# MoE expert stage: PE transposes replaced by Vector 32x32 block transposes over a permuted feature layout, with a DRAM bounce for the gated hidden tile and one more step of pipelining

A Trainium2 kernel in Tile, reviewed for correctness before it was run.

## The reference

~~~python
import numpy as np
import jax
import jax.numpy as jnp
def _softmax(x, axis=-1):
    return jax.nn.softmax(x, axis=axis)
def _gelu(x):
    return jax.nn.gelu(x, approximate=True)
def _silu(x):
    return jax.nn.silu(x)
def _sigmoid(x):
    return jax.nn.sigmoid(x)
def _layernorm(x, axis=-1, eps=1e-05):
    m = jnp.mean(x, axis=axis, keepdims=True)
    v = jnp.var(x, axis=axis, keepdims=True)
    return (x - m) / jnp.sqrt(v + eps)
def _scatter_add(tgt, idx, src, axis=0):
    return tgt.at[idx].add(src)
def _segment_sum(src, seg, n):
    return jax.ops.segment_sum(src, seg, n)
kernel_name = 'mk_xattn_ffn_d1_seqx_r4_17b2b6'
def setup_inputs(seed: int=0):
    np.random.seed(seed)
    _w = jnp.asarray
    def _rec_inputs():
        import jax
        import jax.numpy as jnp
        _rk = jax.random.key(seed)
        x = 7.22e-05 + 1 * jax.random.normal(jax.random.fold_in(_rk, 1), (1, 2048, 256), jnp.float32)
        _lenS = 2048 - jax.random.randint(jax.random.fold_in(_rk, 7), (1,), 0, max(1, 2048 // 4) + 1, jnp.int32)
        _lenS2 = 1601 - jax.random.randint(jax.random.fold_in(_rk, 8), (1,), 0, max(1, 1601 // 4) + 1, jnp.int32)
        _ctx_1024P = jax.random.normal(jax.random.fold_in(_rk, 11), (1, 16, 256), jnp.float32)
        _ctx_1024c = jax.random.dirichlet(jax.random.fold_in(_rk, 511), 0.3 * jnp.ones((16,), jnp.float32), (1, 1601))
        _ctx_1024t = jnp.einsum('bsk,bkd->bsd', _ctx_1024c, _ctx_1024P)
        _ctx_1024t = _ctx_1024t * jax.lax.rsqrt(jnp.mean(jnp.square(_ctx_1024t)) + 1e-12) * 0.953939
        ctx_1024 = 4.13588e-05 + 0.999923 * (_ctx_1024t + 0.3 * jax.random.normal(jax.random.fold_in(_rk, 611), (1, 1601, 256), jnp.float32))
        return (x, ctx_1024)
    x, ctx_1024 = _rec_inputs()
    def _L0_xattn_setup():
        import jax, jax.numpy as jnp
        import numpy as np
        B, S, D, DFF = (4, 512, 256, 1024)
        EPS = 1e-05
        def layernorm(x, gamma, beta):
            mu = jnp.mean(x, axis=-1, keepdims=True)
            var = jnp.var(x, axis=-1, keepdims=True)
            return (x - mu) * jax.lax.rsqrt(var + EPS) * gamma + beta
        def attention(Q, K, V, causal):
            d_k = Q.shape[-1]
            scores = jnp.einsum('bqd,bkd->bqk', Q, K) / jnp.sqrt(jnp.asarray(d_k, Q.dtype))
            if causal:
                q_len, k_len = (scores.shape[-2], scores.shape[-1])
                mask = jnp.tril(jnp.ones((q_len, k_len), dtype=bool))
                scores = jnp.where(mask[None], scores, jnp.asarray(-jnp.inf, scores.dtype))
            w = jax.nn.softmax(scores, axis=-1)
            return jnp.einsum('bqk,bkd->bqd', w, V)
        key = jax.random.key(seed)
        ks = jax.random.split(key, 12)
        sd = 0.02
        return {'y': jax.random.normal(ks[0], (B, S, D), jnp.float32), 'Z': jax.random.normal(ks[1], (B, S, D), jnp.float32), 'w1': jax.random.normal(ks[2], (D, DFF), jnp.float32) * sd, 'b1': jnp.zeros((DFF,), jnp.float32), 'w2': jax.random.normal(ks[3], (DFF, D), jnp.float32) * sd, 'b2': jnp.zeros((D,), jnp.float32), 'g1': jnp.ones((D,), jnp.float32), 'beta1': jnp.zeros((D,), jnp.float32), 'g2': jnp.ones((D,), jnp.float32), 'beta2': jnp.zeros((D,), jnp.float32), 'g3': jnp.ones((D,), jnp.float32), 'beta3': jnp.zeros((D,), jnp.float32)}
    _L0_xattn_all = _L0_xattn_setup()
    _L0_xattn_in = {k: v for k, v in _L0_xattn_all.items() if k in ('w1', 'b1', 'w2', 'b2', 'g1', 'beta1', 'g2', 'beta2', 'g3', 'beta3')}
    del _L0_xattn_all
    def _L0_ffn_setup():
        import jax, jax.numpy as jnp
        import numpy as np
        TOP_K = 2
        key = jax.random.key(seed)
        k0, k1, k2, k3, k4 = jax.random.split(key, 5)
        B, S, H, I, E = (1, 1024, 256, 512, 8)
        hidden_states = jax.random.normal(k0, (B, S, H), dtype=jnp.float32)
        wg = jax.random.normal(k1, (E, H), dtype=jnp.float32) * 0.02
        w1 = jax.random.normal(k2, (E, I, H), dtype=jnp.float32) * 0.02
        w3 = jax.random.normal(k3, (E, I, H), dtype=jnp.float32) * 0.02
        w2 = jax.random.normal(k4, (E, H, I), dtype=jnp.float32) * 0.02
        return {'hidden_states': hidden_states, 'wg': wg, 'w1': w1, 'w3': w3, 'w2': w2}
    _L0_ffn_all = _L0_ffn_setup()
    _L0_ffn_in = {k: v for k, v in _L0_ffn_all.items() if k in ('wg', 'w1', 'w3', 'w2')}
    del _L0_ffn_all
    return {'x': x, 'ctx_1024': ctx_1024, 'L0_xattn_w1': _L0_xattn_in['w1'], 'L0_xattn_b1': _L0_xattn_in['b1'], 'L0_xattn_w2': _L0_xattn_in['w2'], 'L0_xattn_b2': _L0_xattn_in['b2'], 'L0_xattn_g1': _L0_xattn_in['g1'], 'L0_xattn_beta1': _L0_xattn_in['beta1'], 'L0_xattn_g2': _L0_xattn_in['g2'], 'L0_xattn_beta2': _L0_xattn_in['beta2'], 'L0_xattn_g3': _L0_xattn_in['g3'], 'L0_xattn_beta3': _L0_xattn_in['beta3'], 'L0_ffn_wg': _L0_ffn_in['wg'], 'L0_ffn_w1': _L0_ffn_in['w1'], 'L0_ffn_w3': _L0_ffn_in['w3'], 'L0_ffn_w2': _L0_ffn_in['w2']}
def reference(x, ctx_1024, L0_xattn_w1, L0_xattn_b1, L0_xattn_w2, L0_xattn_b2, L0_xattn_g1, L0_xattn_beta1, L0_xattn_g2, L0_xattn_beta2, L0_xattn_g3, L0_xattn_beta3, L0_ffn_wg, L0_ffn_w1, L0_ffn_w3, L0_ffn_w2):
    import jax
    import jax.numpy as jnp
    def _L0_xattn_ref(y, Z, w1, b1, w2, b2, g1, beta1, g2, beta2, g3, beta3):
        import jax, jax.numpy as jnp
        import numpy as np
        B, S, D, DFF = (4, 512, 256, 1024)
        EPS = 1e-05
        def layernorm(x, gamma, beta):
            mu = jnp.mean(x, axis=-1, keepdims=True)
            var = jnp.var(x, axis=-1, keepdims=True)
            return (x - mu) * jax.lax.rsqrt(var + EPS) * gamma + beta
        def attention(Q, K, V, causal):
            d_k = Q.shape[-1]
            scores = jnp.einsum('bqd,bkd->bqk', Q, K) / jnp.sqrt(jnp.asarray(d_k, Q.dtype))
            if causal:
                q_len, k_len = (scores.shape[-2], scores.shape[-1])
                mask = jnp.tril(jnp.ones((q_len, k_len), dtype=bool))
                scores = jnp.where(mask[None], scores, jnp.asarray(-jnp.inf, scores.dtype))
            w = jax.nn.softmax(scores, axis=-1)
            return jnp.einsum('bqk,bkd->bqd', w, V)
        sa = attention(y, y, y, causal=True)
        y = layernorm(y + sa, g1, beta1)
        ca = attention(y, Z, Z, causal=False)
        y = layernorm(y + ca, g2, beta2)
        h = jax.nn.relu(jnp.einsum('bsd,df->bsf', y, w1) + b1)
        ff = jnp.einsum('bsf,fd->bsd', h, w2) + b2
        y = layernorm(y + ff, g3, beta3)
        return y
    def _L0_ffn_ref(hidden_states, wg, w1, w3, w2):
        import jax, jax.numpy as jnp
        import numpy as np
        TOP_K = 2
        orig_shape = hidden_states.shape
        H = orig_shape[-1]
        E = wg.shape[0]
        x = hidden_states.reshape(-1, H)
        router_logits = x @ wg.T
        probs = jax.nn.softmax(router_logits, axis=-1)
        topk_w, topk_idx = jax.lax.top_k(probs, TOP_K)
        topk_w = topk_w / jnp.sum(topk_w, axis=-1, keepdims=True)
        expert_w = jnp.sum(jax.nn.one_hot(topk_idx, E, dtype=x.dtype) * topk_w[..., None], axis=1)
        h1 = jnp.einsum('th,eih->tei', x, w1)
        h3 = jnp.einsum('th,eih->tei', x, w3)
        y = jnp.einsum('tei,ehi->teh', jax.nn.silu(h1) * h3, w2)
        out = jnp.einsum('te,teh->th', expert_w, y)
        return out.reshape(orig_shape)
    x = x + _L0_xattn_ref(_layernorm(x, axis=-1), ctx_1024, L0_xattn_w1, L0_xattn_b1, L0_xattn_w2, L0_xattn_b2, L0_xattn_g1, L0_xattn_beta1, L0_xattn_g2, L0_xattn_beta2, L0_xattn_g3, L0_xattn_beta3)
    x = x + _L0_ffn_ref(_layernorm(x, axis=-1), L0_ffn_wg, L0_ffn_w1, L0_ffn_w3, L0_ffn_w2)
    return x
_drawn_inputs = setup_inputs
def setup_inputs(seed=0):
    import zlib
    import numpy as np
    out = dict(_drawn_inputs(seed))
    spreads = {'L0_xattn_b1': (0.0, 0.362),
     'L0_xattn_b2': (0.0, 0.1),
     'L0_xattn_g1': (1.0, 0.2),
     'L0_xattn_beta1': (0.0, 0.1),
     'L0_xattn_g2': (1.0, 0.2),
     'L0_xattn_beta2': (0.0, 0.1),
     'L0_xattn_g3': (1.0, 0.2),
     'L0_xattn_beta3': (0.0, 0.1)}
    factors = {'L0_ffn_wg': 7.48, 'L0_ffn_w1': 6.58, 'L0_ffn_w3': 6.507, 'L0_ffn_w2': 6.51}
    for name, (base, spread) in spreads.items():
        noise = np.random.default_rng([zlib.crc32(name.encode()), seed]).standard_normal(out[name].shape)
        drawn = base * np.exp(spread * noise) if base else spread * noise
        out[name] = jnp.asarray(drawn.astype(out[name].dtype))
    for name, factor in factors.items():
        out[name] = (out[name] * factor).astype(out[name].dtype)
    return out
~~~

## The kernel before

This version passed the check below.

~~~python
from contextlib import ExitStack
import concourse.bass as bass
import concourse.tile as tile
from concourse import mybir
from concourse.masks import make_identity
from concourse._compat import with_exitstack
F32 = mybir.dt.float32
I32 = mybir.dt.int32
AF = mybir.ActivationFunctionType
ALU = mybir.AluOpType
AX = mybir.AxisListType
EPS = 1e-5
P = 128
@with_exitstack
def xattn_ffn_moe(
    ctx: ExitStack,
    tc: tile.TileContext,
    x: bass.AP,
    z: bass.AP,
    zT: bass.AP,
    w1: bass.AP,
    b1: bass.AP,
    w2: bass.AP,
    b2: bass.AP,
    g1: bass.AP,
    be1: bass.AP,
    g2: bass.AP,
    be2: bass.AP,
    g3: bass.AP,
    be3: bass.AP,
    wgT: bass.AP,
    m1T: bass.AP,
    m3T: bass.AP,
    m2T: bass.AP,
    out: bass.AP,
):
    nc = tc.nc
    S, D = x.shape
    SK = z.shape[0]
    F = w1.shape[1]
    E, _, I = m1T.shape
    NT = S // P
    TB = 512
    NB = S // TB
    TPB = TB // P
    ND = D // P
    NF = F // P
    NI = I // P
    NK = (SK + P - 1) // P
    KFULL = SK // P
    KREST = SK - KFULL * P
    SCALE = 1.0 / float(D) ** 0.5
    NR = NT * P + P
    REG = NR // P
    DUMMY = E * NR
    RW = D + 2
    NA = (2 * (S - TB) - E * (P - 1) + P - 1) // P
    NF_MAX = 2 * S // P
    NBT = NF_MAX - NA
    AHEAD = 3
    MORE = 2
    LATE = 2
    WI, WO = 2 * ND * I, NI * D
    const = ctx.enter_context(tc.tile_pool(name="const", bufs=1))
    rows = ctx.enter_context(tc.tile_pool(name="rows", bufs=1))
    small = ctx.enter_context(tc.tile_pool(name="small", bufs=6))
    work = ctx.enter_context(tc.tile_pool(name="work", bufs=2))
    dram = ctx.enter_context(tc.tile_pool(name="dram", bufs=1, space=bass.MemoryType.DRAM))
    ps_s = ctx.enter_context(tc.tile_pool(name="ps_s", bufs=4, space=bass.MemoryType.PSUM))
    ps_o = ctx.enter_context(tc.tile_pool(name="ps_o", bufs=2, space=bass.MemoryType.PSUM))
    ps_t = ctx.enter_context(tc.tile_pool(name="ps_t", bufs=2, space=bass.MemoryType.PSUM))
    def bank_s(name):
        return ps_s.tile([P, 512], F32, tag="s", name=name)
    def bank_o(name):
        return ps_o.tile([P, 512], F32, tag="o", name=name)
    def bank_t(name):
        return ps_t.tile([P, 512], F32, tag="t", name=name)
    slots = dram.tile([E * NR + P, RW], F32, name="slots")
    acc2 = dram.tile([S + P, D], F32, name="acc2")
    attn = ctx.enter_context(ExitStack())
    zpool = attn.enter_context(tc.tile_pool(name="zpool", bufs=1))
    cp = attn.enter_context(tc.tile_pool(name="cross", bufs=1))
    selfp = attn.enter_context(ExitStack())
    sp = selfp.enter_context(tc.tile_pool(name="selfp", bufs=1))
    xb = [
        sp.tile([P, TPB, D], F32, tag=f"x{b}", name=f"x{b}") for b in range(NB - 1)
    ]
    def load_x(dst, b):
        nc.sync.dma_start(
            dst, x[b * TB : (b + 1) * TB, :].rearrange("(j p) d -> p j d", p=P)
        )
    for j in range(TPB):
        nc.sync.dma_start(xb[0][:, j, :], x[j * P : (j + 1) * P, :])
    for b in range(1, NB - 1):
        load_x(xb[b], b)
    def broadcast(v, name, pool=const):
        t = pool.tile([P, D], F32, tag=name, name=name)
        nc.sync.dma_start(t, v.partition_broadcast(P))
        return t
    g1b, be1b = broadcast(g1, "g1b", sp), broadcast(be1, "be1b", sp)
    zT_sb = zpool.tile([P, ND, SK], F32, tag="zT", name="zT_sb")
    nc.sync.dma_start(zT_sb, zT.rearrange("(c p) k -> p c k", p=P))
    z_sb = zpool.tile([P, NK, D + 1], F32, tag="z", name="z_sb")
    nc.sync.dma_start(
        z_sb[:, :KFULL, :D], z[: KFULL * P, :].rearrange("(k p) d -> p k d", p=P)
    )
    if KREST:
        nc.sync.dma_start(z_sb[:KREST, KFULL, :D], z[KFULL * P :, :])
    g2b, be2b = broadcast(g2, "g2b", zpool), broadcast(be2, "be2b", zpool)
    w1_sb = const.tile([P, ND, F], F32, tag="w1", name="w1_sb")
    nc.sync.dma_start(w1_sb, w1.rearrange("(c p) f -> p c f", p=P))
    b1_sb = const.tile([P, NF], F32, tag="b1", name="b1_sb")
    nc.sync.dma_start(b1_sb, b1)
    w2_sb = const.tile([P, NF, D], F32, tag="w2", name="w2_sb")
    nc.sync.dma_start(w2_sb, w2.rearrange("(c p) d -> p c d", p=P))
    b2b = broadcast(b2, "b2b")
    g3b, be3b = broadcast(g3, "g3b"), broadcast(be3, "be3b")
    wg_sb = const.tile([P, ND, E], F32, tag="wg", name="wg_sb")
    nc.sync.dma_start(wg_sb, wgT.rearrange("(c p) e -> p c e", p=P))
    ident = const.tile([P, P], F32, tag="ident", name="ident")
    make_identity(nc, ident)
    neghalf = const.tile([P, 1], F32, tag="neghalf", name="neghalf")
    nc.gpsimd.memset(neghalf, -0.5)
    def counting(name, shape, pattern, base=0, channel=0, dtype=F32):
        t = const.tile(shape, dtype, tag=name, name=name)
        nc.gpsimd.iota(
            t,
            pattern=pattern,
            base=base,
            channel_multiplier=channel,
            allow_small_or_imprecise_dtypes=True,
        )
        return t
    early = counting("early", [P, E], [[-1, E]], base=E)
    expert = counting("expert", [P, E], [[1, E]])
    region = counting("region", [P, E], [[NR, E]])
    full = counting("full", [P, NT], [[P, NT]], base=P)
    index = counting("index", [P, NF_MAX], [[1, NF_MAX]])
    token = counting("token", [P, NT + 1], [[P, NT + 1]], channel=1, dtype=I32)
    nc.gpsimd.memset(z_sb[:, :, D:], 1.0)
    ones = const.tile([P, P], F32, tag="ones", name="ones")
    nc.gpsimd.memset(ones, 1.0)
    before = const.tile([P, P], F32, tag="before", name="before")
    nc.gpsimd.affine_select(
        before, ones, pattern=[[1, P]], compare_op=ALU.is_gt, fill=0.0, base=0,
        channel_multiplier=-1,
    )
    upto = const.tile([P, E, E], F32, tag="upto", name="upto")
    nc.vector.tensor_tensor(
        upto,
        expert.unsqueeze(2).to_broadcast([P, E, E]),
        expert.unsqueeze(1).to_broadcast([P, E, E]),
        ALU.is_ge,
    )
    empty = const.tile([P, 1, RW], F32, tag="empty", name="empty")
    nc.gpsimd.memset(empty[:, :, : D + 1], 0.0)
    nc.gpsimd.tensor_copy(empty[:, 0, D + 1 :].bitcast(I32), token[:, NT:])
    idle = const.tile([P, RW], F32, tag="idle", name="idle")
    nc.gpsimd.memset(idle[:, : D + 1], 0.0)
    nc.gpsimd.tensor_copy(idle[:, D + 1 :].bitcast(I32), token[:, 0:1])
    raised = []
    def moments(src, name):
        st = small.tile([P, 6], F32, tag="st", name=f"st_{name}")
        nc.vector.bn_stats(st, src)
        mv = small.tile([P, 2], F32, tag="mv", name=f"mv_{name}")
        nc.vector.bn_aggr(mv, st)
        ve = small.tile([P, 1], F32, tag="ve", name=f"ve_{name}")
        nc.vector.tensor_scalar_add(ve, mv[:, 1:2], EPS)
        rs = small.tile([P, 1], F32, tag="rs", name=f"rs_{name}")
        raised.append(nc.gpsimd.tensor_tensor(rs, ve, neghalf, ALU.pow).ins)
        return mv[:, 0:1], rs
    def scaled(dst, src, mean, rs):
        return nc.vector.tensor_scalar(dst, src, mean, rs, ALU.subtract, ALU.mult)
    def normalize(dst, src, name, gain=None, shift=None):
        mean, rs = moments(src, name)
        if gain is None:
            scaled(dst, src, mean, rs)
            return
        n = work.tile([P, D], F32, tag="n", name=f"n_{name}")
        nc.vector.scalar_tensor_tensor(n, src, mean, gain, ALU.subtract, ALU.mult)
        nc.vector.scalar_tensor_tensor(dst, n, rs, shift, ALU.mult, ALU.add)
    def transpose_to(dst, src, name, copy):
        pt = bank_t(f"pt_{name}")
        for c in range(ND):
            nc.tensor.transpose(pt[:, c * P : (c + 1) * P], src[:, c * P : (c + 1) * P], ident)
        copy(dst, pt[:, : ND * P].rearrange("p (c q) -> p c q", c=ND))
    ya = [rows.tile([P, TPB, RW], F32, tag=f"ya{b}", name=f"ya_{b}") for b in range(NB)]
    yT = [rows.tile([P, ND, TB], F32, tag=f"yT{b}", name=f"yT_{b}") for b in range(NB)]
    def row(t):
        return ya[t // TPB][:, t % TPB, :D]
    def turned(t):
        j = t % TPB
        return yT[t // TPB][:, :, j * P : (j + 1) * P]
    y0, y0T = {}, {}
    for t in range(NT):
        y0[t] = sp.tile([P, D + 1], F32, tag=f"y0_{t}", name=f"y0_{t}")
    def ones_of(b):
        for t in range(b * TPB, (b + 1) * TPB):
            nc.gpsimd.memset(y0[t][:, D : D + 1], 1.0)
    def turn_y0(t, copy):
        b, j = divmod(t, TPB)
        transpose_to(y0T[b][:, :, j * P : (j + 1) * P], y0[t], f"y0_{t}", copy)
    def norm0(b):
        ones_of(b)
        for j in range(TPB):
            t = b * TPB + j
            normalize(y0[t][:, :D], xb[b][:, j, :], f"0_{t}")
    def norm0_T(b):
        y0T[b] = sp.tile([P, ND, TB], F32, tag=f"y0T{b}", name=f"y0T_{b}")
        for j in range(TPB):
            turn_y0(b * TPB + j, nc.vector.tensor_copy)
    def first_block():
        y0T[0] = sp.tile([P, ND, TB], F32, tag="y0T0", name="y0T_0")
        of = {}
        with tc.manual_schedule(engines={nc.vector.engine, nc.gpsimd.engine}):
            for j in range(TPB + 1):
                if j < TPB:
                    of[j] = moments(xb[0][:, j, :], f"0_{j}")
                if j > 0:
                    done = scaled(y0[j - 1][:, :D], xb[0][:, j - 1, :], *of[j - 1])
                    turn_y0(j - 1, nc.scalar.copy)
        ones_of(0)
        return done
    def y1_transposes(b):
        for j in range(TPB):
            t = b * TPB + j
            transpose_to(turned(t), row(t), f"y1_{t}", nc.vector.tensor_copy)
    def self_block(b, ptp, hooks):
        acc = [bank_s(f"acc_{b}_{j}") for j in range(TPB)]
        def scores(kt):
            j0 = max(0, kt - b * TPB)
            n = TB - j0 * P
            s = bank_o(f"ss_{b}_{kt}")
            for c in range(ND):
                nc.tensor.matmul(
                    s[:, :n],
                    lhsT=y0T[kt // TPB][:, c, (kt % TPB) * P : (kt % TPB + 1) * P],
                    rhs=y0T[b][:, c, j0 * P :],
                    start=(c == 0),
                    stop=(c == ND - 1),
                )
            pt = ptp.tile([P, TB], F32, tag="pt", name=f"pT_{b}_{kt}")
            nc.scalar.activation(pt[:, :n], s[:, :n], AF.Exp, scale=SCALE)
            if kt >= b * TPB:
                nc.gpsimd.affine_select(
                    pt[:, :P],
                    pt[:, :P],
                    pattern=[[1, P]],
                    compare_op=ALU.is_ge,
                    fill=0.0,
                    base=0,
                    channel_multiplier=-1,
                )
            return pt, j0
        def values(kt, pt, j0):
            for j in range(j0, TPB):
                nc.tensor.matmul(
                    acc[j][:, : D + 1],
                    lhsT=pt[:, (j - j0) * P : (j - j0 + 1) * P],
                    rhs=y0[kt],
                    start=(kt == 0),
                    stop=(kt == b * TPB + j),
                )
            if kt >= b * TPB:
                j = j0
                t = b * TPB + j
                r = small.tile([P, 1], F32, tag="r", name=f"r1_{t}")
                nc.vector.reciprocal(r, acc[j][:, D : D + 1])
                h = work.tile([P, D], F32, tag="h", name=f"h1_{t}")
                nc.vector.scalar_tensor_tensor(
                    h, acc[j][:, :D], r, y0[t][:, :D], ALU.mult, ALU.add
                )
                normalize(row(t), h, f"1_{t}", g1b, be1b)
        last = (b + 1) * TPB - 1
        p = scores(0)
        for kt in range(last + 1):
            nxt = scores(kt + 1) if kt < last else None
            values(kt, *p)
            if kt in hooks:
                hooks[kt]()
            p = nxt
    first = first_block()
    xb.append(sp.tile([P, TPB, D], F32, tag="x0", name=f"x{NB - 1}"))
    load_x(xb[NB - 1], NB - 1)
    for e in range(E):
        nc.sync.dma_start(
            slots[e * NR : (e + 1) * NR, :].rearrange("(k p) c -> p k c", p=P),
            empty.to_broadcast([P, REG, RW]),
        )
    nc.sync.dma_start(slots[DUMMY:, :], idle)
    nc.sync.dma_start(
        acc2.rearrange("(k p) d -> p k d", p=P),
        empty[:, :, :D].to_broadcast([P, NT + 1, D]),
    )
    acted = []
    raw = cp.tile([P, NK, TB], F32, tag="raw", name="raw")
    top = cp.tile([P, TB], F32, tag="top", name="top")
    wide_top = cp.tile([P, TPB, P], F32, tag="wide", name="wide_top")
    top_row = cp.tile([P, TB], F32, tag="toprow", name="top_row")
    def keys(k):
        return P if k < KFULL else KREST
    def cross_scores(b, hooks):
        for k in range(NK):
            n = keys(k)
            s = (bank_o if k < 2 or k % 3 == 0 else bank_s)(f"cs_{b}_{k}")
            for c in range(ND):
                nc.tensor.matmul(
                    s[:n, :],
                    lhsT=zT_sb[:, c, k * P : k * P + n],
                    rhs=yT[b][:, c, :],
                    start=(c == 0),
                    stop=(c == ND - 1),
                )
            acted.append(nc.scalar.copy(raw[:n, k, :], s[:n, :]).ins)
            if k > 0:
                nc.vector.tensor_tensor(
                    top[:n, :], s[:n, :], raw[:n, 0, :] if k == 1 else top[:n, :], ALU.max
                )
            if k in hooks:
                hooks[k]()
    def largest(b):
        tt = bank_t(f"tt_{b}")
        for j in range(TPB):
            nc.tensor.transpose(tt[:, j * P : (j + 1) * P], top[:, j * P : (j + 1) * P], ident)
        m = small.tile([P, TPB], F32, tag="m", name=f"m_{b}", bufs=2)
        nc.vector.reduce_max(m, tt.rearrange("p (j k) -> p j k", k=P), axis=AX.X)
        nc.vector.tensor_copy(wide_top, m.unsqueeze(2).to_broadcast([P, TPB, P]))
    def exponentials(b):
        tw = bank_t(f"tw_{b}")
        for j in range(TPB):
            nc.tensor.transpose(tw[:, j * P : (j + 1) * P], wide_top[:, j, :], ident)
        nc.scalar.copy(top_row, tw)
        for k in range(NK):
            e = raw[: keys(k), k, :]
            nc.vector.tensor_sub(e, e, top_row[: keys(k), :])
            nc.scalar.activation(e, e, AF.Exp, scale=SCALE)
    def cross_values(b, js, hooks):
        acc = {j: bank_s(f"co_{b}_{j}") for j in js}
        for k in range(NK):
            n = keys(k)
            for j in js:
                nc.tensor.matmul(
                    acc[j][:, : D + 1],
                    lhsT=raw[:n, k, j * P : (j + 1) * P],
                    rhs=z_sb[:n, k, :],
                    start=(k == 0),
                    stop=(k == NK - 1),
                )
            if k in hooks:
                hooks[k]()
        for j in js:
            t = b * TPB + j
            r = small.tile([P, 1], F32, tag="r", name=f"r2_{t}")
            nc.vector.reciprocal(r, acc[j][:, D : D + 1])
            nc.vector.scalar_tensor_tensor(
                row(t), acc[j][:, :D], r, row(t), ALU.mult, ALU.add
            )
        for j in js:
            t = b * TPB + j
            normalize(row(t), row(t), f"2_{t}", g2b, be2b)
    def y2_transposes(b, js):
        for j in js:
            t = b * TPB + j
            transpose_to(turned(t), row(t), f"y2_{t}", nc.scalar.copy)
    ALL = range(TPB)
    ptp = selfp.enter_context(tc.tile_pool(name="ptp", bufs=4))
    ctx.enter_context(tc.manual_schedule(engines={nc.tensor.engine}))
    for b in range(NB):
        if b == 0:
            with tc.issue_after(first.ins):
                norm0(1)
        elif b + 1 < NB:
            norm0(b + 1)
        def between(b=b):
            if b + 1 < NB:
                norm0_T(b + 1)
            if b > 0:
                y1_transposes(b - 1)
        hooks = {1: between}
        if b == NB - 1:
            cross_scores(0, {})
            hooks[2] = lambda: largest(0)
            hooks[4] = lambda: exponentials(0)
        self_block(b, ptp, hooks)
    selfp.close()
    fp = ctx.enter_context(tc.tile_pool(name="ffn", bufs=2, side="right"))
    wopool = ctx.enter_context(tc.tile_pool(name="wopool", bufs=1, side="right"))
    wo = wopool.tile([P, E * WO], F32, tag="wo", name="wo")
    for e in range(E):
        nc.sync.dma_start(
            wo[:, e * WO : (e + 1) * WO].rearrange("p (c d) -> p c d", c=NI),
            m2T[e].rearrange("(c p) d -> p c d", p=P),
        )
    xfs = {}
    def ffn(b, js, hooks):
        if b not in xfs:
            xfs[b] = fp.tile([P, TPB, D], F32, tag="xf", name=f"xf_{b}", bufs=1)
            load_x(xfs[b], b)
        xf, acc, yb = xfs[b], {}, {}
        q0, n = js[0] * P, len(js) * P
        def hidden(f):
            s = bank_o(f"fh_{b}_{q0}_{f}")
            for c in range(ND):
                nc.tensor.matmul(
                    s[:, :n],
                    lhsT=w1_sb[:, c, f * P : (f + 1) * P],
                    rhs=yT[b][:, c, q0 : q0 + n],
                    start=(c == 0),
                    stop=(c == ND - 1),
                )
            h = fp.tile([P, TB], F32, tag="h", name=f"fhs_{b}_{q0}_{f}", bufs=3)
            acted.append(
                nc.scalar.activation(
                    h[:, :n], s[:, :n], AF.Relu, bias=b1_sb[:, f : f + 1]
                ).ins
            )
            return h
        def out_of(f, h):
            for i, j in enumerate(js):
                if f == 0:
                    if i % 2 == 0:
                        bank = bank_s(f"fo_{b}_{j}")
                    acc[j] = bank[:, i % 2 * D : (i % 2 + 1) * D]
                nc.tensor.matmul(
                    acc[j],
                    lhsT=h[:, i * P : (i + 1) * P],
                    rhs=w2_sb[:, f, :],
                    start=(f == 0 and i % 2 == 0),
                    stop=(f == NF - 1),
                    skip_group_check=True,
                )
        for j in js:
            t = b * TPB + j
            yb[j] = fp.tile([P, D], F32, tag=f"yb{j}", name=f"yb_{t}", bufs=1)
            nc.gpsimd.tensor_add(yb[j], row(t), b2b)
            nc.gpsimd.tensor_add(xf[:, j, :], xf[:, j, :], be3b)
        h = hidden(0)
        for f in range(NF):
            nxt = hidden(f + 1) if f + 1 < NF else None
            out_of(f, h)
            if f in hooks:
                hooks[f]()
            h = nxt
        for j in js:
            nc.vector.tensor_add(yb[j], acc[j], yb[j])
        for j in js:
            t = b * TPB + j
            xt = xf[:, j, :]
            normalize(xt, yb[j], f"3_{t}", g3b, xt)
            normalize(row(t), xt, f"4_{t}")
        if js[-1] == TPB - 1:
            keep(b, xf)
    def keep(b, xf):
        nc.sync.dma_start(
            out[b * TB : (b + 1) * TB, :].rearrange("(j p) d -> p j d", p=P), xf
        )
    carry = {-1: region}
    def three(b):
        def t3(n, k=TPB, bufs=1):
            return small.tile([P, k, E], F32, tag=f"r_{n}", name=f"{n}_{b}", bufs=bufs)
        def t2(n):
            return small.tile([P, TPB], F32, tag=f"r_{n}", name=f"{n}_{b}", bufs=1)
        return t3, t2
    def route(b):
        t3, t2 = three(b)
        for j in range(TPB):
            t = b * TPB + j
            transpose_to(turned(t), row(t), f"xn_{t}", nc.scalar.copy)
        lp = bank_t(f"lp_{b}")
        lps = lp[:, : TPB * E].rearrange("p (j e) -> p j e", e=E)
        for j in range(TPB):
            for c in range(ND):
                nc.tensor.matmul(
                    lps[:, j, :],
                    lhsT=turned(b * TPB + j)[:, c, :],
                    rhs=wg_sb[:, c, :],
                    start=(c == 0),
                    stop=(c == ND - 1),
                )
        def wide(a):
            return a.unsqueeze(2).to_broadcast([P, TPB, E])
        lg = t3("lg")
        nc.vector.tensor_copy(lg, lps)
        lm = t2("lm")
        nc.vector.reduce_max(lm, lg, axis=AX.X)
        ls = t3("ls")
        nc.vector.tensor_sub(ls, lg, wide(lm))
        pe = t3("pe")
        nc.scalar.activation(pe, ls, AF.Exp)
        ps = t2("ps")
        nc.vector.reduce_sum(ps, pe, axis=AX.X)
        pr = t2("pr")
        nc.vector.reciprocal(pr, ps)
        p1 = t3("p1")
        nc.vector.tensor_mul(p1, pe, wide(pr))
        def top(p, n):
            m = t2(f"m{n}")
            nc.vector.reduce_max(m, p, axis=AX.X)
            eq = t3(f"eq{n}")
            nc.vector.tensor_tensor(eq, p, wide(m), ALU.is_equal)
            key = t3(f"key{n}")
            nc.vector.tensor_mul(key, eq, early.unsqueeze(1).to_broadcast([P, TPB, E]))
            km = t2(f"km{n}")
            nc.vector.reduce_max(km, key, axis=AX.X)
            sel = t3(f"sel{n}")
            nc.vector.tensor_tensor(sel, key, wide(km), ALU.is_equal)
            return m, sel
        ma, sa = top(p1, "a")
        p2 = t3("p2")
        nc.vector.scalar_tensor_tensor(p2, sa, -2.0, p1, ALU.mult, ALU.add)
        mb, sb = top(p2, "b")
        den = t2("den")
        nc.vector.tensor_add(den, ma, mb)
        rd = t2("rd")
        nc.vector.reciprocal(rd, den)
        both = t3("both")
        nc.vector.tensor_add(both, sa, sb)
        return lambda: place(b, both, sa, sb, ma, mb, rd)
    def place(b, both, sa, sb, ma, mb, rd):
        t3, t2 = three(b)
        pp = bank_t(f"pp_{b}")
        flat = both.rearrange("p j e -> p (j e)")
        nc.tensor.matmul(pp[:, : TPB * E], lhsT=before, rhs=flat, start=True, stop=True)
        nc.tensor.matmul(
            pp[:, TPB * E : 2 * TPB * E], lhsT=ones, rhs=flat, start=True, stop=True
        )
        rank, here = (
            pp[:, n * TPB * E : (n + 1) * TPB * E].rearrange("p (j e) -> p j e", e=E)
            for n in range(2)
        )
        off = t3("off", TPB + 1, bufs=2)
        nc.vector.tensor_copy(off[:, 0, :], carry[b - 1])
        for j in range(TPB):
            nc.vector.tensor_add(off[:, j + 1, :], off[:, j, :], here[:, j, :])
        carry[b] = off[:, TPB, :]
        slot = t3("slot")
        nc.vector.tensor_add(slot, off[:, :TPB, :], rank)
        xc = fp.tile([P, TPB, RW], F32, tag="xc", name=f"xc_{b}", bufs=1)
        with tc.issue_after(acted[-1]):
            nc.scalar.copy(xc[:, :, :D], ya[b][:, :, :D])
        for n, m, sel, rows_ in (("a", ma, sa, ya[b]), ("b", mb, sb, xc)):
            nc.vector.tensor_mul(rows_[:, :, D], m, rd)
            with tc.issue_after(raised[-1]):
                nc.gpsimd.tensor_copy(
                    rows_[:, :, D + 1].bitcast(I32), token[:, b * TPB : (b + 1) * TPB]
                )
            at = t3(f"at{n}")
            nc.vector.tensor_mul(at, sel, slot)
            to = t2(f"to{n}")
            nc.vector.reduce_sum(to, at, axis=AX.X)
            ti = small.tile([P, TPB], I32, tag=f"ti{n}", name=f"ti{n}_{b}", bufs=1)
            nc.vector.tensor_copy(ti, to)
            for j in range(TPB):
                put = nc.gpsimd.indirect_dma_start(
                    out=slots[:, :],
                    out_offset=bass.IndirectOffsetOnAxis(ap=ti[:, j : j + 1], axis=0),
                    in_=rows_[:, j, :],
                    in_offset=None,
                ).ins
                tc.declare_no_dep(put, group="puts", reason="other rows")
                tc.add_to_no_dep_group("puts", put)
                if b == NB - 1:
                    tc.declare_no_dep(put, group="full", reason="other rows")
                    tc.add_to_no_dep_group("late", put)
    def table(name, shape, dtype=F32):
        return small.tile([P, *shape], dtype, tag=f"t_{name}", name=name, bufs=1)
    def summed(name, a, b_, shape):
        m = table(f"{name}_m", shape)
        nc.vector.tensor_mul(m, a, b_)
        r = table(name, shape[:1])
        nc.vector.reduce_sum(r, m, axis=AX.X)
        return r
    def filled(n, b):
        cnt = table(f"cnt{n}", [E])
        nc.vector.tensor_sub(cnt, carry[b], region)
        ge = table(f"ge{n}", [E, NT])
        nc.vector.tensor_tensor(
            ge,
            cnt.unsqueeze(2).to_broadcast([P, E, NT]),
            full.unsqueeze(1).to_broadcast([P, E, NT]),
            ALU.is_ge,
        )
        f = table(f"f{n}", [E])
        nc.vector.reduce_sum(f, ge, axis=AX.X)
        return f
    def running(n, f):
        return summed(f"run{n}", upto, f.unsqueeze(1).to_broadcast([P, E, E]), [E, E])
    def spread(n, run, f, many):
        le = table(f"le{n}", [many, E])
        nc.vector.tensor_tensor(
            le,
            run.unsqueeze(1).to_broadcast([P, many, E]),
            index[:, :many].unsqueeze(2).to_broadcast([P, many, E]),
            ALU.is_le,
        )
        ex = table(f"ex{n}", [many])
        nc.vector.reduce_sum(ex, le, axis=AX.X)
        prev = summed(f"prev{n}", le, f.unsqueeze(1).to_broadcast([P, many, E]), [many, E])
        k = table(f"k{n}", [many])
        nc.vector.tensor_sub(k, index[:, :many], prev)
        return ex, k
    def first_rows(n, ex, k, many):
        r = table(f"row{n}", [many])
        nc.vector.scalar_tensor_tensor(r, ex, float(REG), k, ALU.mult, ALU.add)
        return r
    def whole(n, a, many, by):
        f = table(f"{n}_f", [many])
        nc.vector.tensor_scalar_mul(f, a, float(by))
        i = table(f"{n}_i", [many], I32)
        nc.vector.tensor_copy(i, f)
        return i
    def at_weights(n, ex, many):
        return whole(f"{n}i", ex, many, WI), whole(f"{n}o", ex, many, WO)
    def tables_a():
        f = filled("a", NB - 2)
        run = running("a", f)
        ex, k = spread("a", run, f, NA)
        r = first_rows("a", ex, k, NA)
        done = table("done", [E])
        nc.vector.tensor_sub(done, f, run)
        nc.vector.tensor_scalar_add(done, done, float(NA))
        nc.vector.tensor_scalar_max(done, done, 0.0)
        nc.vector.tensor_tensor(done, done, f, ALU.min)
        return at_weights("exa", ex, NA), whole("rowa", r, NA, P), done
    def tables_b(done):
        f = filled("b", NB - 1)
        part = first_rows("p", expert, f, E)
        left = table("left", [E])
        nc.vector.tensor_sub(left, f, done)
        run = running("b", left)
        ex, k = spread("b", run, left, NBT)
        same = table("same", [NBT, E])
        nc.vector.tensor_tensor(
            same,
            ex.unsqueeze(2).to_broadcast([P, NBT, E]),
            expert.unsqueeze(1).to_broadcast([P, NBT, E]),
            ALU.is_equal,
        )
        skip = summed("skip", same, done.unsqueeze(1).to_broadcast([P, NBT, E]), [NBT, E])
        nc.vector.tensor_add(k, k, skip)
        r = first_rows("b", ex, k, NBT)
        none = table("none", [NBT])
        nc.vector.tensor_scalar(none, ex, float(E), None, ALU.is_ge)
        nc.vector.tensor_sub(ex, ex, none)
        n = NBT - 1
        there = table("there", [2])
        nc.vector.tensor_scalar(there[:, 0:1], none[:, n:], -1.0, 1.0, ALU.mult, ALU.add)
        nc.vector.tensor_sub(there[:, 1:2], r[:, n:], part[:, E - 1 :])
        nc.vector.tensor_mul(there[:, 1:2], there[:, 1:2], there[:, 0:1])
        nc.vector.tensor_add(part[:, E - 1 :], part[:, E - 1 :], there[:, 1:2])
        more = table("more", [1], I32)
        m = NBT - 1 - MORE
        nc.vector.tensor_scalar(more, none[:, m : m + 1], -1.0, 1.0, ALU.mult, ALU.add)
        miss = table("miss", [NBT])
        nc.vector.tensor_scalar(miss, r, -1.0, float(DUMMY // P), ALU.mult, ALU.add)
        nc.vector.tensor_mul(miss, miss, none)
        nc.vector.tensor_add(r, r, miss)
        return (
            at_weights("exb", ex, NBT),
            whole("rowb", r, NBT, P),
            at_weights("exp", ex[:, n:], 1),
            whole("rowp", part, E, P),
            more,
        )
    tabs, routed = {}, {}
    def route_at(b):
        routed[b] = route(b)
    def place_at(b):
        routed[b]()
        if b == NB - 2:
            tabs["exa"], tabs["rowa"], tabs["done"] = tables_a()
    for b in range(NB - 1):
        cross_values(b, ALL, {9: lambda: route_at(b - 1)} if b > 0 else {})
        hooks = {9: lambda: y2_transposes(b, ALL)}
        if b == 0:
            hooks[4] = lambda: y1_transposes(NB - 1)
        else:
            hooks[3] = lambda: place_at(b - 1)
        cross_scores(b + 1, hooks)
        ffn(b, ALL, {1: lambda: largest(b + 1), 3: lambda: exponentials(b + 1)})
    b, H = NB - 1, TPB // 2
    cross_values(b, ALL[:H], {})
    cross_values(b, ALL[H:], {8: lambda: route_at(b - 1)})
    attn.close()
    wpool = ctx.enter_context(tc.tile_pool(name="wpool", bufs=1))
    wi = wpool.tile([P, E * WI], F32, tag="wi", name="wi")
    for e in range(E):
        for n, m in enumerate((m1T, m3T)):
            o = e * WI + n * ND * I
            nc.sync.dma_start(
                wi[:, o : o + ND * I].rearrange("p (c i) -> p c i", c=ND),
                m[e].rearrange("(c p) i -> p c i", p=P),
            )
    mp = ctx.enter_context(tc.tile_pool(name="moe", bufs=2))
    def fetch(name, at):
        r = nc.sync.value_load(at, min_val=0, max_val=DUMMY)
        xs = mp.tile([P, RW], F32, tag="xs", name=f"xs_{name}", bufs=AHEAD + 5)
        got = nc.sync.dma_start(xs, slots[bass.ds(r, P), :]).ins
        if name[0] == "a":
            tc.declare_no_dep(got, group="late", reason="other rows")
            tc.add_to_no_dep_group("full", got)
        return xs
    def turn_in(name, xs):
        xT = mp.tile([P, ND, P], F32, tag="xT", name=f"xT_{name}", bufs=3)
        transpose_to(xT, xs, f"xs_{name}", nc.vector.tensor_copy)
        return xT
    def weights_at(ex):
        if isinstance(ex, int):
            return ex * WI, ex * WO
        return tuple(
            nc.tensor.value_load(a, min_val=0, max_val=(E - 1) * by)
            for a, by in zip(ex, (WI, WO))
        )
    def hidden(name, xT, w, n, into):
        for c in range(ND):
            nc.tensor.matmul(
                into,
                lhsT=xT[:, c, :],
                rhs=wi[:, bass.ds(w[0] + (n * ND + c) * I, I)],
                start=(c == 0),
                stop=(c == ND - 1),
            )
    def turn_out(name, g):
        tp = bank_t(f"gtp_{name}")
        for i in range(NI):
            nc.tensor.transpose(tp[:, i * P : (i + 1) * P], g[:, i * P : (i + 1) * P], ident)
        gT = mp.tile([P, NI, P], F32, tag="gT", name=f"gT_{name}")
        nc.scalar.copy(gT, tp.rearrange("p (i q) -> p i q", q=P))
        return gT
    def product(name, xs, gT, w, into):
        y = bank_o(f"y_{name}")
        for i in range(NI):
            nc.tensor.matmul(
                y[:, :D],
                lhsT=gT[:, i, :],
                rhs=wo[:, bass.ds(w[1] + i * D, D)],
                start=(i == 0),
                stop=(i == NI - 1),
            )
        yw = mp.tile([P, D], F32, tag="yw", name=f"yw_{name}", bufs=4)
        nc.vector.tensor_scalar_mul(yw, y[:, :D], xs[:, D : D + 1])
        nc.gpsimd.indirect_dma_start(
            out=into,
            out_offset=bass.IndirectOffsetOnAxis(ap=xs[:, D + 1 :].bitcast(I32), axis=0),
            in_=yw,
            in_offset=None,
            compute_op=ALU.add,
        )
    tiles = [(f"a{i}", "rowa", i, "exa", out) for i in range(NA)]
    tiles += [(f"p{e}", "rowp", e, e if e < E - 1 else "exp", acc2) for e in range(E)]
    tiles += [(f"b{i}", "rowb", i, "exb", out) for i in range(NBT - 1)]
    xs, xT = {}, {}
    def fetch_tile(n):
        if n < len(tiles):
            name, row_of, i, _, _ = tiles[n]
            xs[n] = fetch(name, tabs[row_of][0:1, i : i + 1])
    def turn_tile(n):
        if n < len(tiles):
            xT[n] = turn_in(tiles[n][0], xs[n])
    y2_transposes(b, ALL[:H])
    ffn(b, ALL[:H], {2: lambda: place_at(b - 1)})
    for n in range(AHEAD):
        fetch_tile(n)
    y2_transposes(b, ALL[H:])
    ffn(b, ALL[H:], {})
    turn_tile(0)
    turn_tile(1)
    def expert_of(n):
        if n < len(tiles):
            _, _, i, ex, _ = tiles[n]
            if isinstance(ex, str):
                i = 0 if ex == "exp" else i
                ex = [a[0:1, i : i + 1] for a in tabs[ex]]
            ws[n] = weights_at(ex)
    ws = {}
    def run(first, end, between):
        last = None
        for n in range(first, end + 1):
            name, _, _, _, into = tiles[min(n, end - 1)]
            if n < end:
                w = ws.pop(n)
                h1, h3 = bank_s(f"h1_{name}"), bank_s(f"h3_{name}")
                hidden(name, xT[n], w, 0, h1)
                g = mp.tile([P, I], F32, tag="g", name=f"g_{name}")
                acted.append(nc.scalar.activation(g, h1, AF.Silu).ins)
            if last is not None:
                gT = turn_out(last[0], last[2])
            if n < end:
                hidden(name, xT.pop(n), w, 1, h3)
                nc.vector.tensor_mul(g, g, h3)
                if n + AHEAD < end:
                    fetch_tile(n + AHEAD)
            if last is not None:
                product(last[0], last[1], gT, *last[3:])
            if n < end:
                between(n)
                if n + 2 < end:
                    turn_tile(n + 2)
                if n + 1 < end:
                    expert_of(n + 1)
                last = (name, xs.pop(n), g, w, into)
    def between(n):
        if n == LATE:
            route_at(NB - 1)
        if n == LATE + 2:
            place_at(NB - 1)
            tabs["exb"], tabs["rowb"], tabs["exp"], tabs["rowp"], tabs["more"] = tables_b(
                tabs["done"]
            )
        if n == NA + E:
            nc.gpsimd.dma_start(out, acc2[:S, :], accum_op=ALU.add, max_dma_last_dim=4 * D)
            tabs["more"] = nc.values_load(tabs["more"][0:1, :], min_val=0, max_val=1)
    expert_of(0)
    sure = len(tiles) - MORE
    run(0, sure, between)
    with tc.If(tabs["more"] > 0):
        for n in range(sure, len(tiles)):
            fetch_tile(n)
        turn_tile(sure)
        turn_tile(sure + 1)
        expert_of(sure)
        run(sure, len(tiles), lambda n: None)
def kernel(**inputs):
    import numpy as _np
    import concourse.bacc as _bacc
    import concourse.tile as _tile
    from concourse import mybir as _mybir
    from concourse.bass_utils import run_bass_kernel_spmd as _run
    a = {k.replace("L0_", ""): _np.asarray(v) for k, v in inputs.items()}
    x, z = a["x"][0], a["ctx_1024"][0]
    sent = {
        "x": x,
        "z": z,
        "zT": z.T,
        "w1": a["xattn_w1"],
        "b1": a["xattn_b1"].reshape(-1, P).T,
        "w2": a["xattn_w2"],
        "b2": a["xattn_b2"],
        "g1": a["xattn_g1"],
        "be1": a["xattn_beta1"],
        "g2": a["xattn_g2"],
        "be2": a["xattn_beta2"],
        "g3": a["xattn_g3"],
        "be3": a["xattn_beta3"],
        "wgT": a["ffn_wg"].T,
        "m1T": a["ffn_w1"].transpose(0, 2, 1),
        "m3T": a["ffn_w3"].transpose(0, 2, 1),
        "m2T": a["ffn_w2"].transpose(0, 2, 1),
    }
    nc = _bacc.Bacc("TRN2", target_bir_lowering=False, num_devices=1)
    arrays, args = {}, []
    for name, v in sent.items():
        v = _np.ascontiguousarray(v)
        arrays[f"in_{name}_dram"] = v
        args.append(
            nc.dram_tensor(
                f"in_{name}_dram", v.shape, _mybir.dt.from_np(v.dtype), kind="ExternalInput"
            ).ap()
        )
    args.append(nc.dram_tensor("out_0_dram", x.shape, F32, kind="ExternalOutput").ap())
    with _tile.TileContext(nc) as tc:
        xattn_ffn_moe(tc, *args)
    r = _run(nc, [arrays], core_ids=[0])
    return r.results[0]["out_0_dram"].reshape(inputs["x"].shape)
~~~

## The change

The change takes the input and hidden-state transposes of the expert stage off the TensorEngine. Normalized rows are stored with their features regrouped by 32-wide quarters, so that four strided DMAs per tile lay the rows out for one Vector 32x32 block transpose; the router weights are loaded in the matching order. For tiles 8 to 35 the gated hidden tile goes through a DRAM buffer to be regrouped the same way, the token and weight columns are fetched in the resulting row order, and the output product runs one trip later. From tile 8 on, the Vector, Scalar and Sync engines are held to program order so that this pipeline keeps its shape.

~~~diff
--- before.py
+++ after.py
@@ -59,8 +59,10 @@
     NBT = NF_MAX - NA
     AHEAD = 3
     MORE = 2
     LATE = 2
+    Q = 32
+    NQ = P // Q
     WI, WO = 2 * ND * I, NI * D
     const = ctx.enter_context(tc.tile_pool(name="const", bufs=1))
     rows = ctx.enter_context(tc.tile_pool(name="rows", bufs=1))
     small = ctx.enter_context(tc.tile_pool(name="small", bufs=6))
@@ -115,9 +117,14 @@
     nc.sync.dma_start(w2_sb, w2.rearrange("(c p) d -> p c d", p=P))
     b2b = broadcast(b2, "b2b")
     g3b, be3b = broadcast(g3, "g3b"), broadcast(be3, "be3b")
     wg_sb = const.tile([P, ND, E], F32, tag="wg", name="wg_sb")
-    nc.sync.dma_start(wg_sb, wgT.rearrange("(c p) e -> p c e", p=P))
+    for a in range(NQ // ND):
+        for c in range(ND):
+            nc.sync.dma_start(
+                wg_sb[(a * ND + c) * Q : (a * ND + c + 1) * Q],
+                wgT.rearrange("(c m a r) e -> a c r m e", m=ND, a=NQ // ND, r=Q)[a, c],
+            )
     ident = const.tile([P, P], F32, tag="ident", name="ident")
     make_identity(nc, ident)
     neghalf = const.tile([P, 1], F32, tag="neghalf", name="neghalf")
     nc.gpsimd.memset(neghalf, -0.5)
@@ -170,10 +177,10 @@
         raised.append(nc.gpsimd.tensor_tensor(rs, ve, neghalf, ALU.pow).ins)
         return mv[:, 0:1], rs
     def scaled(dst, src, mean, rs):
         return nc.vector.tensor_scalar(dst, src, mean, rs, ALU.subtract, ALU.mult)
-    def normalize(dst, src, name, gain=None, shift=None):
-        mean, rs = moments(src, name)
+    def normalize(dst, src, name, gain=None, shift=None, whole=None):
+        mean, rs = moments(src if whole is None else whole, name)
         if gain is None:
             scaled(dst, src, mean, rs)
             return
         n = work.tile([P, D], F32, tag="n", name=f"n_{name}")
@@ -446,9 +453,14 @@
         for j in js:
             t = b * TPB + j
             xt = xf[:, j, :]
             normalize(xt, yb[j], f"3_{t}", g3b, xt)
-            normalize(row(t), xt, f"4_{t}")
+            normalize(
+                row(t).rearrange("p (q c r) -> p c q r", q=NQ, r=Q),
+                xt.rearrange("p (c q r) -> p c q r", q=NQ, r=Q),
+                f"4_{t}",
+                whole=xt,
+            )
         if js[-1] == TPB - 1:
             keep(b, xf)
     def keep(b, xf):
         nc.sync.dma_start(
@@ -691,19 +703,39 @@
                 wi[:, o : o + ND * I].rearrange("p (c i) -> p c i", c=ND),
                 m[e].rearrange("(c p) i -> p c i", p=P),
             )
     mp = ctx.enter_context(tc.tile_pool(name="moe", bufs=2))
-    def fetch(name, at):
+    gdram = ctx.enter_context(tc.tile_pool(name="gdram", bufs=3, space=bass.MemoryType.DRAM))
+    sure = NA + E + NBT - 1 - MORE
+    SENT = LATE + 6
+    sent = range(SENT, sure - 1)
+    def fetch(n, name, at):
         r = nc.sync.value_load(at, min_val=0, max_val=DUMMY)
-        xs = mp.tile([P, RW], F32, tag="xs", name=f"xs_{name}", bufs=AHEAD + 5)
-        got = nc.sync.dma_start(xs, slots[bass.ds(r, P), :]).ins
+        xs = mp.tile([P, NQ, D // NQ], F32, tag="xs", name=f"xs_{name}", bufs=AHEAD + 1)
+        at_token = mp.tile([P, RW - D], F32, tag="at", name=f"at_{name}", bufs=AHEAD + 7)
+        of = slots[bass.ds(r, P), :]
+        gets = [
+            nc.sync.dma_start(
+                xs[q * Q : (q + 1) * Q],
+                of[:, q * (D // NQ) : (q + 1) * (D // NQ)].rearrange("(i t) n -> t i n", t=Q),
+            ).ins
+            for q in range(NQ)
+        ]
+        order = "(t i) n -> i t n" if n in sent else "(i t) n -> i t n"
+        gets.append(
+            nc.sync.dma_start(at_token, of[:, D:].rearrange(order, i=NQ)).ins
+        )
         if name[0] == "a":
-            tc.declare_no_dep(got, group="late", reason="other rows")
-            tc.add_to_no_dep_group("full", got)
-        return xs
+            for got in gets:
+                tc.declare_no_dep(got, group="late", reason="other rows")
+                tc.add_to_no_dep_group("full", got)
+        return xs, at_token
     def turn_in(name, xs):
         xT = mp.tile([P, ND, P], F32, tag="xT", name=f"xT_{name}", bufs=3)
-        transpose_to(xT, xs, f"xs_{name}", nc.vector.tensor_copy)
+        nc.vector.transpose(
+            xT.rearrange("p c (i t) -> p i c t", t=Q),
+            xs.rearrange("p i (c r) -> p i c r", r=Q),
+        )
         return xT
     def weights_at(ex):
         if isinstance(ex, int):
             return ex * WI, ex * WO
@@ -719,16 +751,35 @@
                 rhs=wi[:, bass.ds(w[0] + (n * ND + c) * I, I)],
                 start=(c == 0),
                 stop=(c == ND - 1),
             )
+    def by_quarter(a):
+        return a.rearrange("p (c q r) -> p q c r", q=NQ, r=Q)
+    def send_out(name, g):
+        by_q = gdram.tile([NQ, P, I // NQ], F32, tag="gq", name=f"gq_{name}")
+        nc.scalar.dma_start(
+            by_q.rearrange("q p n -> p q n"), g.rearrange("p (q n) -> p q n", q=NQ)
+        )
+        return by_q
+    def get_back(name, by_q):
+        gb = mp.tile([P, NQ, I // NQ], F32, tag="gb", name=f"gb_{name}")
+        nc.scalar.dma_start(gb, by_q.rearrange("q (t i) n -> (q t) i n", i=NQ))
+        return gb
+    def turn_sent(name, gb):
+        gT = mp.tile([P, NI, P], F32, tag="gT", name=f"gT_{name}")
+        nc.vector.transpose(
+            gT.rearrange("p c (i t) -> p i c t", t=Q),
+            gb.rearrange("p i (c r) -> p i c r", r=Q),
+        )
+        return gT
     def turn_out(name, g):
         tp = bank_t(f"gtp_{name}")
         for i in range(NI):
             nc.tensor.transpose(tp[:, i * P : (i + 1) * P], g[:, i * P : (i + 1) * P], ident)
         gT = mp.tile([P, NI, P], F32, tag="gT", name=f"gT_{name}")
         nc.scalar.copy(gT, tp.rearrange("p (i q) -> p i q", q=P))
         return gT
-    def product(name, xs, gT, w, into):
+    def product(name, at_token, gT, w, into):
         y = bank_o(f"y_{name}")
         for i in range(NI):
             nc.tensor.matmul(
                 y[:, :D],
@@ -736,28 +787,28 @@
                 rhs=wo[:, bass.ds(w[1] + i * D, D)],
                 start=(i == 0),
                 stop=(i == NI - 1),
             )
-        yw = mp.tile([P, D], F32, tag="yw", name=f"yw_{name}", bufs=4)
-        nc.vector.tensor_scalar_mul(yw, y[:, :D], xs[:, D : D + 1])
+        yw = mp.tile([P, D], F32, tag="yw", name=f"yw_{name}", bufs=3)
+        nc.vector.tensor_scalar_mul(yw, y[:, :D], at_token[:, 0:1])
         nc.gpsimd.indirect_dma_start(
             out=into,
-            out_offset=bass.IndirectOffsetOnAxis(ap=xs[:, D + 1 :].bitcast(I32), axis=0),
+            out_offset=bass.IndirectOffsetOnAxis(ap=at_token[:, 1:].bitcast(I32), axis=0),
             in_=yw,
             in_offset=None,
             compute_op=ALU.add,
         )
     tiles = [(f"a{i}", "rowa", i, "exa", out) for i in range(NA)]
     tiles += [(f"p{e}", "rowp", e, e if e < E - 1 else "exp", acc2) for e in range(E)]
     tiles += [(f"b{i}", "rowb", i, "exb", out) for i in range(NBT - 1)]
-    xs, xT = {}, {}
+    xs, at_token, xT = {}, {}, {}
     def fetch_tile(n):
         if n < len(tiles):
             name, row_of, i, _, _ = tiles[n]
-            xs[n] = fetch(name, tabs[row_of][0:1, i : i + 1])
+            xs[n], at_token[n] = fetch(n, name, tabs[row_of][0:1, i : i + 1])
     def turn_tile(n):
         if n < len(tiles):
-            xT[n] = turn_in(tiles[n][0], xs[n])
+            xT[n] = turn_in(tiles[n][0], xs.pop(n))
     y2_transposes(b, ALL[:H])
     ffn(b, ALL[:H], {2: lambda: place_at(b - 1)})
     for n in range(AHEAD):
         fetch_tile(n)
@@ -773,46 +824,70 @@
                 ex = [a[0:1, i : i + 1] for a in tabs[ex]]
             ws[n] = weights_at(ex)
     ws = {}
     def run(first, end, between):
-        last = None
+        behind = {}
         for n in range(first, end + 1):
             name, _, _, _, into = tiles[min(n, end - 1)]
+            if n == SENT:
+                by_hand = {nc.vector.engine, nc.scalar.engine, nc.sync.engine}
+                ctx.enter_context(tc.manual_schedule(engines=by_hand))
             if n < end:
                 w = ws.pop(n)
                 h1, h3 = bank_s(f"h1_{name}"), bank_s(f"h3_{name}")
                 hidden(name, xT[n], w, 0, h1)
                 g = mp.tile([P, I], F32, tag="g", name=f"g_{name}")
-                acted.append(nc.scalar.activation(g, h1, AF.Silu).ins)
-            if last is not None:
+                if n in sent:
+                    silu = nc.scalar.activation(
+                        g.rearrange("p (q c r) -> p c q r", q=NQ, r=Q),
+                        h1.rearrange("p (c q r) -> p c q r", q=NQ, r=Q),
+                        AF.Silu,
+                    )
+                else:
+                    silu = nc.scalar.activation(g, h1, AF.Silu)
+                acted.append(silu.ins)
+            if n - 1 in sent:
+                gb = get_back(last[0], by_q)
+            elif n > first:
                 gT = turn_out(last[0], last[2])
             if n < end:
                 hidden(name, xT.pop(n), w, 1, h3)
-                nc.vector.tensor_mul(g, g, h3)
-                if n + AHEAD < end:
-                    fetch_tile(n + AHEAD)
-            if last is not None:
+                if n in sent:
+                    nc.vector.tensor_mul(
+                        g.rearrange("p (q c r) -> p q c r", q=NQ, r=Q),
+                        g.rearrange("p (q c r) -> p q c r", q=NQ, r=Q),
+                        by_quarter(h3),
+                    )
+                    by_q = send_out(name, g)
+                else:
+                    nc.vector.tensor_mul(g, g, h3)
+            if n - 2 in behind:
+                product(*behind.pop(n - 2))
+            if n - 1 in sent:
+                behind[n - 1] = (*last[:2], turn_sent(last[0], gb), *last[3:])
+            elif n > first:
                 product(last[0], last[1], gT, *last[3:])
             if n < end:
                 between(n)
                 if n + 2 < end:
                     turn_tile(n + 2)
+                if n + AHEAD < end:
+                    fetch_tile(n + AHEAD)
                 if n + 1 < end:
                     expert_of(n + 1)
-                last = (name, xs.pop(n), g, w, into)
+                last = (name, at_token.pop(n), g, w, into)
     def between(n):
         if n == LATE:
             route_at(NB - 1)
         if n == LATE + 2:
             place_at(NB - 1)
             tabs["exb"], tabs["rowb"], tabs["exp"], tabs["rowp"], tabs["more"] = tables_b(
                 tabs["done"]
             )
-        if n == NA + E:
+        if n == NA + E + 1:
             nc.gpsimd.dma_start(out, acc2[:S, :], accum_op=ALU.add, max_dma_last_dim=4 * D)
             tabs["more"] = nc.values_load(tabs["more"][0:1, :], min_val=0, max_val=1)
     expert_of(0)
-    sure = len(tiles) - MORE
     run(0, sure, between)
     with tc.If(tabs["more"] > 0):
         for n in range(sure, len(tiles)):
             fetch_tile(n)
~~~

## The check

The check is the build for the chip, then a run in the instruction-level simulator with its race detector on. The run must end, and the outputs must be finite and agree with the reference within bounds. The ways it can end:

A. it passes
B. a data race: two accesses to the same memory (SBUF, PSUM or DRAM) that nothing orders, a PSUM bank conflict among them
C. a semaphore race: a wait that different increments can meet, or an increment or clear that is not ordered with a wait and can change what the wait sees
D. deadlock or hang: instructions wait on each other for ever, whether the build finds the cycle, the simulator stops, or the run times out
E. NaN or inf turns up in an output or on the way
F. wrong values: finite, but they differ from the reference by more than the check allows
G. a read of memory that was never written or still holds another tile's data, or an access out of bounds
H. the build refuses the kernel: no space, an operand or instruction that the hardware rules do not allow, or a check of the builder such as low-precision accumulation
I. the chip stops the program with an error

## The review, before the run

Sizes: D=256, I=512, E=8, NA=17, NBT=15, so 39 tiles, `sure`=37, SENT=8 and `sent`=8..35.

**Row layout.** `normalize(... whole=xt)` stores feature c·128+q·32+r at column q·64+c·32+r. Statistics still come from the plain `xt`. `route` transposes columns in chunks of 128, so chunk m, partition (a·2+c)·32+r holds feature c·128+(2m+a)·32+r. The wg load `"(c m a r) e -> a c r m e"` puts c·128+m·64+a·32+r there. These are equal. `xc` and the puts copy the same order, and `out` is written from `xf`, which is not permuted.

**Input transpose.** `xs[q*32+t, i, c*32+r]` is row i·32+t, feature c·128+q·32+r. The Trainium skill's page "VectorE: DVE Perf Modes" says the engine transposes each 32x32 block independently. That gives `xT[q*32+r, c, i*32+t]`, which is what `hidden` expects.

**Hidden transpose.** `g` holds quarter q at q·128+c·32+r in both the silu and the multiply. `by_q[q,p,n]` is read back as `"q (t i) n -> (q t) i n"`; the strides 16384 = 32·512 merge. After `turn_sent`, column i·32+t is row 4t+i. `at_token` uses `"(t i) n -> i t n"` exactly for `n in sent`, so weights and token ids follow the same order. Tile 36 and the tiles in the `If` keep the plain order and `turn_out`.

**Trip edges.**
- n=8: `turn_out(7)` and `product(7)`.
- n=9: `get_back(8)`.
- n=10: `product(8)`.
- n=36: `product(34)`, `turn_sent(35)`.
- n=37: `turn_out(36)`, `product(35)`, `product(36)`. Nothing is left in `behind`.
- `by_q` is read before it is reassigned.
- The acc2 merge moves to n=26, where `product(24)` (the last p tile) precedes `between(26)`. The first b product, tile 25, comes at n=27.

**Slots against program order.**
- `g` (2): trip n reuses n-2, whose send was issued in trip n-2.
- `gb` (2): the tile for n-1 reuses n-3, turned in trip n-2.
- `gT` (2): the tile for n-1 reuses n-3, consumed by the product in trip n-1.
- `gq`: the tile for n-3 is read back in trip n-2.
- `xs` (4): turned one trip after its fetch at the latest.
- `at` (10): about six live. `xT` (3) and `yw` (3) are also safe.
- PSUM `s` (4): h1/h3 of n reuse those of n-2. `o` (2) is evacuated at once.

Program order therefore satisfies every slot wait. In manual order ACT runs silu n, get n-1, send n, and Vector runs mul n, yw n-2, turn n-1, turn-in n+2. There is no cycle.

**Races.** by_q, g and gb are Tile tiles, so DMA completion is tracked even with send and get on one queue. All five gets of an "a" tile join the no-dep groups; they read the same 128 rows as the single old get, so the disjointness from late puts still holds.

**Space.** The moe pool goes from about 23.8 KB to 22.8 KB per partition. gdram is DRAM.

**Uninitialised reads.** The four DMAs cover all of `xs`, and the 2-column DMA covers `at_token`.

**Operands.** The new access patterns have at most three free dims. That fits the three 3-D patterns given for tensor_tensor on the skill's page "DVE: scalar operands, raw-bit mode, write accounting and state across instructions".

**Numerics.** Only the router's summation order changes, so a top-2 flip needs a gap near 1e-6.

**Least trust.** `nc.sync.dma_start(at_token, of[:, D:].rearrange(order, i=NQ))` pairs a [128,2] destination with a [4,32,2] source. The counts match at 256, and the page "DMA: Bandwidth & Descriptors" records a DMA whose two sides split their dims differently. A strict shape check would refuse it. If the destination were split to match, partition steps would land in a later dim. Next come the 4-D patterns given to `nc.vector.transpose`, and `manual_schedule` entered inside another.

A 0.75, B 0.02, C 0.02, D 0.04, E 0.01, F 0.05, G 0.03, H 0.07, I 0.01

Forecast: A

## The result

The version passed the check. It also gave the right result on a Trainium2 chip.

## Why

The version passed the check and gave the right result on a Trainium2 chip. No earlier try and no run with a part left out is shown, so what follows is read from the code and agrees with that result.

**One permutation, carried everywhere.** `normalize` stores feature c·128+q·32+r at column q·64+c·32+r. The router cuts those rows into 128-column chunks, so chunk m, partition (a·2+c)·32+r holds feature c·128+m·64+a·32+r. The pattern `"(c m a r) e -> a c r m e"` loads `wg_sb` in that order. With the old `"(c p) e -> p c e"` load, the logits would have paired features with the wrong weights and stayed finite. `whole=xt` keeps the mean and variance on the flat row.

**Block transposes.** Each 32x32 block turns within its own 32 partitions, so data for partition group q must already lie in that group. The four loads `xs[q * Q : (q + 1) * Q]` arrange this for the input. For the hidden tile, `by_q` in DRAM is written by quarter and read as `"q (t i) n -> (q t) i n"`. The result is `gT[q*32+r, c, i*32+t]`, which holds row 4t+i.

**Row order of the tokens.** A sent tile leaves `product` with row 4t+i at partition i·32+t. `order = "(t i) n -> i t n" if n in sent else "(i t) n -> i t n"` gives `at_token` the same order. Here `sent` is 8 to 35. The same test `n in sent` picks the layout of `g`, and `n - 1 in sent` picks the way back. Had the range behind `order` alone been off by one, a tile's outputs would have been scaled by other rows' weights and added to other tokens; a slip in the layout of `g` alone would have paired hidden features with the wrong rows of the output weights.

**DRAM bounce.** `send_out` and `get_back` both issue from `nc.scalar`. `by_q` is a pool tile, so Tile tracks the write and the later read and places the wait; sharing the issuing engine is not relied on.

**Pipelining under program order.** In trip n, `product(*behind.pop(n - 2))` precedes `turn_sent(last[0], gb)`. The two `gT` slots suffice because the tile for n-1 replaces n-3, consumed in trip n-1. `gb` for n-1 replaces n-3, turned in trip n-2. `xs` has four slots, and in trip n `fetch_tile(n + AHEAD)` replaces tile n-1, which was turned no later than trip n-3 or before the first trip, so the slot wanted is already free. Every holder comes before its waiter in code order, so the hand-ordered engines form no cycle.

**The merge of `acc2`.** The last p tile is number 24. Its product now comes in trip 26, ahead of `between(26)`, and the condition became `if n == NA + E + 1:`, which is 26. The old value 25 would have put the merge before that product in the code. Its sums would then have missed `out`. That variant was not run.

**Last trip.** At n=37, `turn_out` handles tile 36, then `product` runs for 35 and for 36. `behind` ends empty.

**Open.** The run shows that the builder took the [128,2] destination against the [4,32,2] source and the 4-D patterns of `nc.vector.transpose`. It does not show how either is lowered. No margin of the output error is shown, nor whether the `If` branch ran with these inputs.

## On a chip

The write of `by_q` and its read issue from one queue, and by the DMA page cited in the review a queue does not order two DMAs; the order rests on the wait that Tile places for the pool tile. The check's race detector covers DRAM and found no pair of accesses that nothing orders. The chip run gave the right result, which agrees with that wait being there but does not prove it by itself.

## The review in hindsight

The forecast was right. The deciding step was following one feature index and one row index through every rearrangement, above all "After `turn_sent`, column i·32+t is row 4t+i" and its match with `order` for `n in sent`. The trip-edge list and the slot counts closed the ends of the pipeline and the moved merge.

Two places were left weaker than the text suggests. The least-trusted spot, the `at_token` load, leaned on a record of DRAM-to-DRAM copies that says nothing about an SBUF destination, so it neither supported nor closed the doubt; the accepted build closed the doubt of a refusal, and the right values the doubt of a wrong address. The check of `nc.vector.transpose` settled the block geometry but not the 4-byte element type, although the table of transpose paths on the cited page gives its times only for bf16. That question belonged beside the 4-D patterns under H.

## What to carry to other kernels

When a layout is permuted to suit a block transpose, follow one element's index through the store, each load, the transpose and every other consumer, including weights and per-row scales. When a pipeline gains a stage, recount each slot against the trip of its last use, list the first and last trips, and recheck the place of every event that must follow the last product. When a tile bounces through DRAM, find what makes the read wait for the write; sharing a queue does not.
